# Re-laid SBUF placement of the FFN ring, weight slots, g_rows and y_sb, with a second matmul order in the down projection

A Trainium2 kernel in raw Bass, reviewed for correctness before it was run.

## The reference

~~~python
import numpy as np
import jax
import jax.numpy as jnp
def _softmax(x, axis=-1):
    return jax.nn.softmax(x, axis=axis)
def _gelu(x):
    return jax.nn.gelu(x, approximate=True)
def _silu(x):
    return jax.nn.silu(x)
def _sigmoid(x):
    return jax.nn.sigmoid(x)
def _layernorm(x, axis=-1, eps=1e-05):
    m = jnp.mean(x, axis=axis, keepdims=True)
    v = jnp.var(x, axis=axis, keepdims=True)
    return (x - m) / jnp.sqrt(v + eps)
def _scatter_add(tgt, idx, src, axis=0):
    return tgt.at[idx].add(src)
def _segment_sum(src, seg, n):
    return jax.ops.segment_sum(src, seg, n)
kernel_name = 'mk_adaln_d1_jaxref_r4_1923bd'
def setup_inputs(seed: int=0):
    np.random.seed(seed)
    _w = jnp.asarray
    def _L0_attn_setup():
        import jax, jax.numpy as jnp
        import numpy as np
        D = 256
        HS = 128
        NKV = 2
        def apply_rope(x):
            d = x.shape[-1]
            T = x.shape[-2]
            positions = jnp.arange(0, d, 2, dtype=jnp.float32)
            theta = 10000.0 ** (-2.0 * positions / d)
            angles = jnp.arange(T, dtype=jnp.float32)[:, None] * theta[None, :]
            cos, sin = (jnp.cos(angles), jnp.sin(angles))
            xr = x.reshape(x.shape[:-1] + (d // 2, 2))
            out = jnp.stack([xr[..., 0] * cos - xr[..., 1] * sin, xr[..., 1] * cos + xr[..., 0] * sin], axis=-1)
            return out.reshape(x.shape)
        key = jax.random.key(seed)
        k1, k2, k3, k4, k5 = jax.random.split(key, 5)
        B, T = (4, 512)
        x = jax.random.normal(k1, (B, T, D), dtype=jnp.float32)
        s = 1.0 / np.sqrt(D)
        Wq = jax.random.normal(k2, (NKV, HS, D), dtype=jnp.float32) * s
        Wk = jax.random.normal(k3, (HS, D), dtype=jnp.float32) * s
        Wv = jax.random.normal(k4, (HS, D), dtype=jnp.float32) * s
        Wo = jax.random.normal(k5, (D, NKV * HS), dtype=jnp.float32) * (1.0 / np.sqrt(NKV * HS))
        return {'x': x, 'Wq': Wq, 'Wk': Wk, 'Wv': Wv, 'Wo': Wo}
    _L0_attn_in = _L0_attn_setup()
    def _L0_ffn_setup():
        import jax, jax.numpy as jnp
        import numpy as np
        MAX_THRESHOLD = 0.125
        key = jax.random.key(seed)
        ks = jax.random.split(key, 5)
        B, S, D, FF, E = (2, 512, 256, 1024, 8)
        sd = 1.0 / np.sqrt(D)
        sf = 1.0 / np.sqrt(FF)
        return {'inputs': jax.random.normal(ks[0], (B, S, D), dtype=jnp.float32), 'Wg': jax.random.normal(ks[1], (D, E), dtype=jnp.float32) * sd, 'bg': jnp.zeros((E,), dtype=jnp.float32), 'Wt': jax.random.normal(ks[2], (D, 1), dtype=jnp.float32) * sd, 'bt': jnp.zeros((1,), dtype=jnp.float32), 'W1': jax.random.normal(ks[3], (E, D, FF), dtype=jnp.float32) * sd, 'b1': jnp.zeros((E, FF), dtype=jnp.float32), 'W2': jax.random.normal(ks[4], (E, FF, D), dtype=jnp.float32) * sf, 'b2': jnp.zeros((E, D), dtype=jnp.float32)}
    _L0_ffn_in = _L0_ffn_setup()
    _L0_c = _w((lambda *s: np.random.randn(*s).astype(np.float32) * 0.05)(2, 256))
    _L0_wmod = _w((lambda *s: np.random.randn(*s).astype(np.float32) * 0.05)(256, 6 * 256) * 256 ** (-0.5))
    _d = {'L0_attn_x': _L0_attn_in['x'], 'L0_attn_Wq': _L0_attn_in['Wq'], 'L0_attn_Wk': _L0_attn_in['Wk'], 'L0_attn_Wv': _L0_attn_in['Wv'], 'L0_attn_Wo': _L0_attn_in['Wo'], 'L0_ffn_Wg': _L0_ffn_in['Wg'], 'L0_ffn_bg': _L0_ffn_in['bg'], 'L0_ffn_Wt': _L0_ffn_in['Wt'], 'L0_ffn_bt': _L0_ffn_in['bt'], 'L0_ffn_W1': _L0_ffn_in['W1'], 'L0_ffn_b1': _L0_ffn_in['b1'], 'L0_ffn_W2': _L0_ffn_in['W2'], 'L0_ffn_b2': _L0_ffn_in['b2'], 'L0_c': _L0_c, 'L0_wmod': _L0_wmod}
    _x0 = _d['L0_attn_x']
    _d['L0_attn_x'] = jax.random.normal(jax.random.fold_in(jax.random.key(seed), 1), (2, 2048, 256), dtype=_x0.dtype)
    del _x0
    return _d
def reference(L0_attn_x, L0_attn_Wq, L0_attn_Wk, L0_attn_Wv, L0_attn_Wo, L0_ffn_Wg, L0_ffn_bg, L0_ffn_Wt, L0_ffn_bt, L0_ffn_W1, L0_ffn_b1, L0_ffn_W2, L0_ffn_b2, L0_c, L0_wmod):
    def _L0_attn_ref(x, Wq, Wk, Wv, Wo):
        import jax, jax.numpy as jnp
        import numpy as np
        D = 256
        HS = 128
        NKV = 2
        def apply_rope(x):
            d = x.shape[-1]
            T = x.shape[-2]
            positions = jnp.arange(0, d, 2, dtype=jnp.float32)
            theta = 10000.0 ** (-2.0 * positions / d)
            angles = jnp.arange(T, dtype=jnp.float32)[:, None] * theta[None, :]
            cos, sin = (jnp.cos(angles), jnp.sin(angles))
            xr = x.reshape(x.shape[:-1] + (d // 2, 2))
            out = jnp.stack([xr[..., 0] * cos - xr[..., 1] * sin, xr[..., 1] * cos + xr[..., 0] * sin], axis=-1)
            return out.reshape(x.shape)
        B, T, _ = x.shape
        k = apply_rope(x @ Wk.T)
        v = x @ Wv.T
        q = jnp.einsum('btd,hkd->bhtk', x, Wq)
        q = apply_rope(q)
        scale = HS ** (-0.5)
        scores = jnp.einsum('bhtk,bsk->bhts', q, k) * scale
        causal = jnp.tril(jnp.ones((T, T), dtype=bool))
        scores = jnp.where(causal, scores, -jnp.inf)
        w = jax.nn.softmax(scores, axis=-1)
        out = jnp.einsum('bhts,bsk->bhtk', w, v)
        out = out.transpose(0, 2, 1, 3).reshape(B, T, NKV * HS)
        return out @ Wo.T
    def _L0_ffn_ref(inputs, Wg, bg, Wt, bt, W1, b1, W2, b2):
        import jax, jax.numpy as jnp
        import numpy as np
        MAX_THRESHOLD = 0.125
        x = inputs.reshape(-1, inputs.shape[-1])
        gate = jax.nn.softmax(x @ Wg + bg, axis=-1)
        thr = jax.nn.sigmoid(x @ Wt + bt) * MAX_THRESHOLD
        adapted = gate - thr
        mask = (adapted >= 0).astype(x.dtype)
        w = adapted * mask
        s = jnp.sum(w, axis=-1, keepdims=True)
        s = jnp.where(s == 0, jnp.ones_like(s), s)
        w = w / s
        h = jax.nn.gelu(jnp.einsum('td,edf->etf', x, W1) + b1[:, None, :])
        eo = jnp.einsum('etf,efd->etd', h, W2) + b2[:, None, :]
        out = jnp.einsum('te,etd->td', w, eo)
        return out.reshape(inputs.shape)
    x = L0_attn_x
    mod = (_silu(L0_c) @ L0_wmod).reshape(L0_c.shape[0], 6, 1, -1)
    sa, ca, ga, sb, cb, gb = (mod[:, 0], mod[:, 1], mod[:, 2], mod[:, 3], mod[:, 4], mod[:, 5])
    ga = (2 * (ga >= 0) - 1) * jnp.maximum(jnp.abs(ga), 0.25)
    gb = (2 * (gb >= 0) - 1) * jnp.maximum(jnp.abs(gb), 0.25)
    h = _layernorm(x, axis=-1) * (1 + ca) + sa
    x = x + ga * _L0_attn_ref(h, L0_attn_Wq, L0_attn_Wk, L0_attn_Wv, L0_attn_Wo)
    h = _layernorm(x, axis=-1) * (1 + cb) + sb
    x = x + gb * _L0_ffn_ref(h, L0_ffn_Wg, L0_ffn_bg, L0_ffn_Wt, L0_ffn_bt, L0_ffn_W1, L0_ffn_b1, L0_ffn_W2, L0_ffn_b2)
    return x
_drawn_inputs = setup_inputs
def setup_inputs(seed=0):
    import zlib
    import numpy as np
    out = dict(_drawn_inputs(seed))
    spreads = {'L0_ffn_bg': (0.0, 0.8), 'L0_ffn_b1': (0.0, 0.758), 'L0_ffn_b2': (0.0, 0.514)}
    factors = {'L0_ffn_Wt': 3.948}
    for name, (base, spread) in spreads.items():
        noise = np.random.default_rng([zlib.crc32(name.encode()), seed]).standard_normal(out[name].shape)
        drawn = base * np.exp(spread * noise) if base else spread * noise
        out[name] = jnp.asarray(drawn.astype(out[name].dtype))
    for name, factor in factors.items():
        out[name] = (out[name] * factor).astype(out[name].dtype)
    return out
~~~

## The kernel before

This version passed the check below.

Parts that the change does not touch are left out, as marked.

~~~python
from contextlib import ExitStack
import concourse.bass as bass
from concourse import mybir
F32 = mybir.dt.float32
F32R = mybir.dt.float32r
ALU = mybir.AluOpType
ACT = mybir.ActivationFunctionType
AX_X = mybir.AxisListType.X
P = 128
B, T, D = 2, 2048, 256
HS, NH = 128, 2
E, FF = 8, 1024
KD = D // P
NT = T // P
TILES = B * NT
FT = FF // P
UNIT = 4
UTOK = UNIT * P
UNITS = TILES // UNIT
QKV = (NH + 2) * HS
ROT = (NH + 1) * HS
SCALE = float(HS) ** -0.5
EPS = 1e-5
HUGE = 3.0e38
NG = E + 1
MAX_THRESHOLD = 0.125
GT = NT // 2
PAIRS = 2
FS = FT // 2
GROUPS = B * E * PAIRS * FS
SLOTS = 4
RING = 5
SPLIT_STEPS = 12
COLS_WIDE, GATE_WIDE = 32, 4
LEAD = 14
AHEAD, BEHIND = 4, 2
XS, PBUF, SUM_SLOTS = 8, 2, 4
QS = 3
SPLIT_FROM = 2
WHOLE_SLOTS = 2
SPLIT_SLOTS = 3
EARLY = 2 * SPLIT_FROM
QUARTERS = TILES // 4
COS_FIRST = 4
S_BANKS, T_BANKS, M_BANKS = 2, 3, 2
FIRST_FILL = 11
FILL_UNTIL, FILL_SHARE, FILL_NS = 40000, 0.8, 215
G1_STEPS, G2_STEPS, WO_STEPS = 2, 12, (4, 3, 4)
RSTD_STEPS = 6
XA_DVE = 4
# ... lines 51 to 55 left out
SEQ = tile_order()
POS = {bt: i for i, bt in enumerate(SEQ)}
BATCH = [b for b, _ in SEQ]
TIME = [t for _, t in SEQ]
QUARTER_ENDS = [POS[n // 4, n % 4 * 4 + 3] for n in range(QUARTERS)]
QUARTER_ORDER = sorted(range(QUARTERS), key=lambda n: QUARTER_ENDS[n])
LAST_OLD = max(POS[0, t] for t in range(NT))
LATE = {("Y", TILES - 1, 0), ("xb", TILES - 1, 0), ("bT", TILES - 1, 0), ("norm", TILES - 1 + BEHIND, 0),
        ("rstd", TILES - 1 + BEHIND, 0), ("gate", QUARTERS - 1, 0), ("G1", B - 1, 0), ("G2", B - 1, 0)}
SPLIT_PHASES = (1650, 1350, 1600, 2400, 1500)
SUM_NAMES = ("T1", "T2", "T4", "T3")
PRE = (("rows", 0), ("gates", 0), ("cols", 0), ("rows", 1), ("gates", 1))
PRE_AFTER = (None, 0, 2, 3, 4)
# ... lines 69 to 100 left out
STAGES = stages_by_kind()
AT = {stage: n + 1 for stages in STAGES.values() for n, stage in enumerate(stages)}
TOTAL = {kind: len(stages) for kind, stages in STAGES.items()}
def ring(stages, slots):
    slot = {stage: n % slots for n, stage in enumerate(stages)}
    return slot, {stage: stages[n - slots] if n >= slots else None for n, stage in enumerate(stages)}
def is_split(g):
    return g >= SPLIT_FROM
WHOLE_SLOT, WHOLE_BEFORE = ring([s for s in STAGES["T"] if not is_split(s[2])], WHOLE_SLOTS)
SPLIT_SLOT, SPLIT_BEFORE = ring([s for s in STAGES["T"] if is_split(s[2])], SPLIT_SLOTS)
PT_SLOT, PT_BEFORE = {**WHOLE_SLOT, **SPLIT_SLOT}, {**WHOLE_BEFORE, **SPLIT_BEFORE}
LOADED = {("x", i, 0, "SP"): t for i, t in enumerate((3900.0, 6500.0, 10600.0, 11200.0, 15100.0, 15500.0, 15900.0, 16300.0))}
# ... lines 113 to 217 left out
PATIENCE = {
# ... lines 219 to 227 left out
PASS_ON = {"PE": 260, "ACT": 120, "DVE": 120, "POOL": 130, "SP": 0}
T_READER = {"T": "ACT", "aT": "DVE", "bT": "ACT"}
M_READER = {"qkv": "ACT", "Y": "DVE", "rotT": "DVE", "gate": "DVE"}
# ... lines 231 to 239 left out
def order_stages(patience):
# ... lines 241 to 252 left out
    while heads:
# ... lines 254 to 276 left out
        ends[(*stage, engine)] = free[engine] = start + length
        orders[engine].append(stage)
        if banks:
            last_in[banks][turn[banks] % len(last_in[banks])] = stage
# ... lines 281 to 285 left out
ORDER, ENDS = order_stages(PATIENCE)
def idle_fill():
    fill, free = {}, 1000.0
    for stage in ORDER["PE"]:
        length = next(n for engine, n, _ in parts_of(stage) if engine == "PE")
        gap = ENDS[(*stage, "PE")] - length - free
        free = ENDS[(*stage, "PE")]
        if free < FILL_UNTIL and gap > 600:
            fill[stage] = int(FILL_SHARE * gap / FILL_NS)
    return fill
FILL = idle_fill()
WEIGHTS_AT = min(i for i in range(TILES - 1) if ENDS["Y", i, 0, "DVE"] > ENDS["rope", TILES - 1, 0, "POOL"])
# ... lines 298 to 303 left out
T_BANK, T_BEFORE, T_LAST = turns(tuple(T_READER), T_BANKS)
M_BANK, M_BEFORE, M_LAST = turns(("pre", *M_READER), M_BANKS)
def adaln_block(nc, x, wqkvT, woT, wgt, bgt, w1, b1, w2, b2, c, wmod, cos, sin, ident, mask, out):
    xf = x.rearrange("b (t p) d -> p (b t) d", p=P)
    of = out.rearrange("b (t p) d -> p (b t) d", p=P)
    x1_dram = nc.dram_tensor("x1_scratch", [P, TILES, D], F32).ap()
    gT_dram = nc.dram_tensor("gates_scratch", [B, NT * E, P], F32).ap()
    outer = ExitStack()
    with outer:
        def sem(name):
            return outer.enter_context(nc.semaphore(name))
        def keep(name, shape, dt=F32):
            return outer.enter_context(nc.sbuf_tensor(name, shape, dt))
        banks = [outer.enter_context(nc.psum_tensor(f"bank{i}", [P, 512], F32)) for i in range(8)]
        h2f = keep("h2f", [P, B, PAIRS, KD, 2 * UTOK])
        ident_sb = keep("ident_sb", [P, P])
        gates = keep("gates", [P, TILES, E])
        out_gates = keep("out_gates", [P, B, D])
        b2_cols = keep("b2_cols", [P, E, KD])
        b1_cols = keep("b1_cols", [P, E * FT])
        def with_(stack):
            return lambda name, shape, dt=F32: stack.enter_context(nc.sbuf_tensor(name, shape, dt))
        A11, A12, A22, S1, S2, S3, S4 = range(7)
        B11, B21, B22, T1, T2, T3, T4 = range(7)
        SUMS = (T1, T2, T4, T3)
        RAW = ((B11, 0, 0), (B21, 1, 0), (B22, 1, 1))
        t_hi, t_lo, t_f32 = [], [], []
        def token_parts(p):
            t_hi.append(keep(f"t_hi{p}", [P, 7, UTOK], F32R))
            with ExitStack() as sums_:
                sums_.enter_context(nc.sbuf_tensor(f"t_skip{p}", [P, T1, UTOK], F32))
                t_f32.append(sums_.enter_context(nc.sbuf_tensor(f"t_f32_{p}", [P, 7 - T1, UTOK], F32)))
            t_lo.append(keep(f"t_lo{p}", [P, 7, UTOK], F32R))
        w1_hi, w1_lo, w2_both = [], [], []
        def weight_slot():
            i = len(w1_hi)
            w1_hi.append(keep(f"w1_hi{i}", [P, 7, P], F32R))
            w1_lo.append(keep(f"w1_lo{i}", [P, 7, P], F32R))
            w2_both.append(keep(f"w2_both{i}", [P, 2, 2, D], F32R))
        def keys_of(b, sb):
            return (sb(f"k{b}_hi", [P, T], F32R), sb(f"k{b}_lo", [P, T], F32R), sb(f"v{b}", [P, EARLY, HS]),
                    sb(f"v{b}_hi", [P, NT - EARLY, HS], F32R), sb(f"v{b}_lo", [P, NT - EARLY, HS], F32R))
        with ExitStack() as first:
            keys0 = keys_of(0, with_(first))
        token_parts(0)
        o_out = keep("o_out", [P, 2 * D])
        KEYS_MORE = 2 * T + (2 * NT - EARLY) * HS - (2 * 7 * UTOK + 2 * D)
        if KEYS_MORE > 0:
            keep("rest0", [P, KEYS_MORE])
        with ExitStack() as first:
            sb = with_(first)
            cos_sb, sin_sb = sb("cos_sb", [P, NT, HS // 2]), sb("sin_sb", [P, NT, HS // 2])
            rows = sb("rows", [P, B, 2, D])
# ... lines 357 to 359 left out
            qk = sb("qk", [P, ROT])
            rot_c, rot_s, rot = sb("rot_c", [P, ROT]), sb("rot_s", [P, ROT]), sb("rot", [P, ROT])
            idle = sb("idle", [P, P])
            mask_raw, mask_r, ident_r = sb("mask_raw", [P, P]), sb("mask_r", [P, P], F32R), sb("ident_r", [P, P], F32R)
        w1_raw = keep("w1_raw", [P, 2, KD, 2 * P])
        w2_raw = keep("w2_raw", [P, 2, 2, D])
        w_sums = keep("w_sums", [P, 4, P])
        for _ in range(2):
            weight_slot()
        with ExitStack() as first:
            probs = [with_(first)(f"probs{i}", [P, NH, T]) for i in range(PBUF)]
        wqkv_raw = probs[1][:, 0, 0:KD * QKV].rearrange("p (k n) -> p k n", k=KD)
        h_hi, h_lo = keep("h_hi", [P, RING, UTOK], F32R), keep("h_lo", [P, RING, UTOK], F32R)
        g_sb = keep("g_sb", [P, 2, UTOK])
        p1_u3, u2 = keep("p1_u3", [P, UTOK]), keep("u2", [P, UTOK])
        c_sb = keep("c_sb", [P, 2, UTOK])
        with ExitStack() as first:
            sb = with_(first)
            wmod_raw = sb("wmod_raw", [P, KD, 6 * D])
            s_rows = sb("s_rows", [P, KD, B, P])
            wo_size = sb("wo_size", [P, 2 * D])
            wo_raw = sb("wo_raw", [P, NH, D])
            attn_gates = sb("attn_gates", [P, B, D])
        with ExitStack() as first:
            keys1 = keys_of(1, with_(first))
        for _ in range(2, SLOTS):
            weight_slot()
        y_sb = keep("y_sb", [P, 2, KD, UTOK])
        if KEYS_MORE > 0:
            keep("rest1", [P, KEYS_MORE])
        k_hi, k_lo, v_sb, v_hi, v_lo = zip(keys0, keys1)
        with ExitStack() as first:
            sb = with_(first)
            pT = sb("pT", [P, WHOLE_SLOTS, 512])
            pT_hi, pT_lo = sb("pT_hi", [P, SPLIT_SLOTS, 512], F32R), sb("pT_lo", [P, SPLIT_SLOTS, 512], F32R)
            q_hi, q_lo = sb("q_hi", [P, QS, NH * P], F32R), sb("q_lo", [P, QS, NH * P], F32R)
            wo_hi, wo_lo = sb("wo_hi", [P, B, NH, D], F32R), sb("wo_lo", [P, B, NH, D], F32R)
            x_sb = sb("x_sb", [P, XS, D])
            x1_sb, y0_sb = sb("x1_sb", [P, 2, D]), sb("y0_sb", [P, D])
            xb = sb("xb", [P, 2, D])
            o_hi, o_lo = sb("o_hi", [P, NH * P], F32R), sb("o_lo", [P, NH * P], F32R)
            wgt_sb, bgt_sb, logits = sb("wgt_sb", [P, KD, GATE_WIDE * NG]), sb("bgt_sb", [P, NG]), sb("logits", [P, TILES, NG])
            weights = sb("weights", [P, NT, E])
            exp_z, row_a, row_b, thr_a, thr_b = (sb(n, [P, NT]) for n in ("exp_z", "row_a", "row_b", "thr_a", "thr_b"))
            c_cols = sb("c_cols", [P, KD, B])
            c_exp, c_sig, c_rec, s_cols = (sb(n, [P, KD, B]) for n in ("c_exp", "c_sig", "c_rec", "s_cols"))
            mod_cols = sb("mod_cols", [P, B, 2, KD])
            top, neg = sb("top", [P, 2, NH, 4]), sb("neg", [P, 2, NH])
            sums, rsums = sb("sums", [P, SUM_SLOTS, NH]), sb("rsums", [P, NH])
            stats, mv = sb("stats", [P, 2, 2, 6]), sb("mv", [P, 2, 2, 2])
            var_eps, ln_v, rs0, rs1, rs2, rs3, rstd = (sb(n, [P, 2, 2]) for n in (
                "var_eps", "ln_v", "rs0", "rs1", "rs2", "rs3", "rstd"))
            scaled_mean, less_mean = sb("scaled_mean", [P, 2]), sb("less_mean", [P, 2])
        less_max, exps = (o_out[:, B * P + n * P:B * P + (n + 1) * P].rearrange("p (t e) -> p t e", e=E) for n in range(2))
        token_parts(1)
        g_rows = keep("g_rows", [P, 2 * UTOK])
        x1_slabs = keep("x1_slabs", [P, 2, 2 * UTOK])
        og_cols, og_b2, g_cols = keep("og_cols", [P, KD]), keep("og_b2", [P, KD]), keep("g_cols", [P, GT])
        slabs = [x1_slabs[:, i, :].rearrange("p (t d) -> p t d", d=D) for i in range(2)] + [
            h2f[:, 0, 0, i, :].rearrange("p (t d) -> p t d", d=D) for i in range(2)]
        s_ld = [sem(f"s_ld{i}") for i in range(13)]
        (l_ident, l_c, l_wmod, l_wqkv, l_wo, l_cos, l_sin, l_mask, l_wgt, l_bgt, l_b1, l_wgates, l_wrows) = s_ld
        s_x = [sem(f"s_x{i}") for i in range(XS)]
        s_st = [sem(f"s_st{i}") for i in range(2)]
        s_pre_d, act_c, dve_idle = sem("s_pre_d"), sem("act_c"), sem("dve_idle")
        pe_pre, dve_pre, act_pre = sem("pe_pre"), sem("dve_pre"), sem("act_pre")
        act_wq, dve_wq, dve_wo = sem("act_wq"), sem("dve_wq"), sem("dve_wo")
        pe_S, pe_T, pe_PV = sem("pe_S"), sem("pe_T"), sem("pe_PV")
        pe_qkv, pe_rotT, pe_Y, pe_gate = sem("pe_qkv"), sem("pe_rotT"), sem("pe_Y"), sem("pe_gate")
        pe_aT, pe_bT = sem("pe_aT"), sem("pe_bT")
# ... lines 430 to 447 left out
        pe_prod, pe_down, pe_y = sem("pe_prod"), sem("pe_down"), sem("pe_y")
        act_p1, act_g, act_hi = sem("act_p1"), sem("act_g"), sem("act_hi")
        dve_u2, dve_u3, dve_c22 = sem("dve_u2"), sem("dve_u3"), sem("dve_c22")
        dve_c21, dve_c12, dve_lo = sem("dve_c21"), sem("dve_c12"), sem("dve_lo")
# ... lines 452 to 543 left out
        MADE = ("c11", "c22", "c21", "c12")
        USED = ("c11", "c21", "c22", "c12")
        WHERE = {"c11": (0, 0), "c12": (0, 1), "c21": (1, 0), "c22": (1, 1)}
# ... lines 547 to 552 left out
        LAST = B * E * PAIRS - 1
        TURNS = ([(0, p, i) for p in range(PAIRS) for i in range(FS)]
                 + [(1, p, i) for p in (1, 0) for i in range(FS)])
        PARTIAL_FROM = GROUPS - 7
        TURN_AT = {}
# ... lines 558 to 569 left out
        GATES_STORED = 12
        OG_AT = 20
        ADDED = TURNS.index((1, 1, FS - 1)) + 1
        SECOND_LOW = (T2, T3, T1, T4)
        with nc.Block() as block:
            @block.sync
            def _(sp):
# ... lines 577 to 606 left out
                sp.dma_start(b1_cols[:], b1).then_inc(l_b1, 16)
                sp.dma_start(b2_cols[:], b2.rearrange("e (k p) -> p e k", p=P), allow_slow_non_contiguous=True).then_inc(l_b2, 16)
                for i, (b, t) in enumerate(SEQ):
                    if i == WEIGHTS_AT:
# ... lines 611 to 619 left out
                    sp.dma_start(x1_dram[:, b * NT + t:b * NT + t + 1, :],
                                 x1_sb[:, i % 2:i % 2 + 1, :]).then_inc(s_st[i % 2], 16)
                    if ok(i + XS):
                        load_x(i + XS)
# ... lines 624 to 682 left out
            def _(pe):
# ... lines 684 to 722 left out
                def project(i, bank):
# ... lines 724 to 731 left out
                    last.then_inc(pe_Y, 1)
                def turn_tile(source, i, bank, turned_):
                    for k in range(KD):
                        last = nc.tensor.transpose(bank[:, k * P:(k + 1) * P], source[:, i % 2, k * P:(k + 1) * P],
# ... lines 736 to 865 left out
                def product(n, bank, a, b_, start, stop):
                    p, slot = parts(n)[2], slice_of(n) % SLOTS
                    hi, lo = w1_hi[slot][:, a, :], w1_lo[slot][:, a, :]
                    nc.tensor.matmul(bank, hi, t_hi[p][:, b_, :], start=start, stop=False, skip_group_check=True)
                    nc.tensor.matmul(bank, hi, t_lo[p][:, b_, :], start=False, stop=False, skip_group_check=True)
                    nc.tensor.matmul(bank, lo, t_hi[p][:, b_, :], start=False, stop=stop,
                                     skip_group_check=True).then_inc(pe_prod, 1)
                def tokens_ready(n, b_):
                    b, e, p, f = parts(n)
                    if e > 0 or f > 0:
                        return
                    if b == 0 and p == 0:
                        if b_ in (B11, B21, B22):
                            pe.wait_ge(*done(pool_traw, "traw", (B11, B21, B22).index(b_)))
                        else:
                            pe.wait_ge(*done(dve_low, "tlo", (T1, T2, T4, T3).index(b_)))
                    elif b == 0:
                        if b_ in (B11, B21, B22):
                            pe.wait_ge(pool_tlo, (B11, B21, B22).index(b_) + 1)
                        else:
                            pe.wait_ge(dve_tlo, (T2, T3, T1, T4).index(b_) + 1)
                    else:
                        pe.wait_ge(pool_tlo, (2 * b + p) * 3)
                        pe.wait_ge(dve_tlo, (2 * b + p) * 4)
                def down(n, name):
                    b, e, p, fs = parts(n)
                    f, u = WHERE[name]
                    slot, ring = slice_of(n) % SLOTS, tile_of(n, name) % RING
                    first = fs == 0 and name in ("c11", "c22")
                    last = fs == FS - 1 and name in ("c21", "c12")
                    before = n // FS - 1
                    pe.wait_ge(dve_lo, tile_of(n, name) + 1)
                    for k in range(KD):
                        if first and before >= 0:
                            pe.wait_ge(dve_evict, before * 4 + u * 2 + k + 1)
                        elif first and u == 0 and k == 0:
                            wait_t_read(T_LAST[2])
                            wait_m_read(M_LAST[0])
                        elif first and k == 0:
                            pe.wait_ge(*done(dve_x1, "Y", TILES - 1))
                            pe.wait_ge(*done(dve_O, "O", TILES - 1))
                        w_hi, w_lo = (w2_both[slot][:, f, i, k * P:(k + 1) * P] for i in range(2))
                        o = y_banks[u][k]
                        nc.tensor.matmul(o, w_hi, h_hi[:, ring, :], start=first, stop=False, skip_group_check=True)
                        nc.tensor.matmul(o, w_lo, h_hi[:, ring, :], start=False, stop=False, skip_group_check=True)
                        done_ = nc.tensor.matmul(o, w_hi, h_lo[:, ring, :], start=False, stop=last,
                                                 skip_group_check=True)
                        if last and k == 0:
                            done_.then_inc(pe_y, 1)
                    done_.then_inc(pe_down, 1)
                def turned(source, bank, tiles, made_by):
                    for i, t in enumerate(tiles):
                        for k in range(KD):
                            last = nc.tensor.transpose(bank[:, i * D + k * P:i * D + (k + 1) * P],
                                                       source[:, k, t * P:(t + 1) * P], ident_sb[:])
                    last.then_inc(made_by, 1)
                def turn(n):
                    k = TURN_AT[n]
                    b, p, u, half, r = turn_source(k)
                    pe.wait_ge(dve_u2, min(n + 1, GROUPS))
                    pe.wait_ge(pool_acc, adds_before(r, u) + 1)
                    turned(acc_of(b, p, u), bank_b, (2 * half, 2 * half + 1), pe_turn)
# ... lines 928 to 930 left out
                def between(n):
                    if n in TURN_AT:
                        turn(n)
                    if n not in (GATES0_AT, LATE_TURN_AT, LATE_GATE_AT, GATES1_AT):
                        return
                    pe.wait_ge(dve_u2, n + 1)
# ... lines 937 to 958 left out
                for n in range(GROUPS + 1):
                    up = n < GROUPS
                    if up:
# ... lines 962 to 965 left out
                        if n > 0:
                            pe.wait_ge(act_hi, tile_of(n - 1, "c11") + 1)
                        else:
                            pe.wait_ge(dve_M, TOTAL["M"])
                        product(n, bank_a, A11, B11, True, False)
                        if n == 0:
                            wait_m_read(M_LAST[1])
# ... lines 973 to 1012 left out
                    else:
                        pe.wait_ge(act_last, 2)
                        for i, bank in enumerate((bank_a, bank_g)):
                            if i == 0:
                                pe.wait_ge(act_hi, tile_of(GROUPS - 1, "c11") + 1)
                            else:
                                pe.wait_ge(dve_c21, GROUPS)
# ... lines 1020 to 1037 left out
            def _(act):
# ... lines 1039 to 1056 left out
                def normalise_x1(i):
# ... lines 1058 to 1062 left out
                    nc.scalar.activation(xb[:, i % 2, :], x1_sb[:, i % 2, :], ACT.Identity, scale=rstd[:, slot, 1:2],
                                         bias=less_mean[:, slot:slot + 1]).then_inc(act_xb, 1)
                def gate_exps(i):
                    act.wait_ge(*done(dve_G1, "G1", i, 0, G1_STEPS))
# ... lines 1067 to 1069 left out
                for stage in ORDER["ACT"]:
# ... lines 1071 to 1143 left out
                    elif kind == "traw":
                        if i == 0:
                            act.wait_ge(*old_keys_read)
                        part, k, u = RAW[i]
                        nc.scalar.activation(t_hi[0][:, part, :], h2f[:, 0, 0, k, u * UTOK:(u + 1) * UTOK],
                                             ACT.Copy).then_inc(act_raw, 1)
                    elif kind == "tsum":
                        act.wait_ge(*done(dve_sum, "tsum", i))
                        nc.scalar.activation(t_hi[0][:, SUMS[i], :], t_f32[0][:, SUMS[i] - T1, :],
                                             ACT.Copy).then_inc(act_sum, 1)
                def hidden(n, name, source):
                    e, f = parts(n)[1], 2 * parts(n)[3] + WHERE[name][0]
                    m = tile_of(n, name)
                    bias = b1_cols[:, e * FT + f:e * FT + f + 1]
                    if m >= 2:
                        act.wait_ge(dve_lo, m - 1)
                    nc.scalar.activation(g_sb[:, m % 2, :], source, ACT.Gelu_apprx_tanh, bias=bias).then_inc(act_g, 1)
                    if m >= RING:
                        before = m - RING
                        act.wait_ge(pe_down, used(before // 4, MADE[before % 4]) + 1)
                    nc.scalar.activation(h_hi[:, m % RING, :], source, ACT.Gelu_apprx_tanh, bias=bias).then_inc(act_hi, 1)
                def cast_tokens(n):
                    b, e, p, f = parts(n + FS)
                    if n + FS >= GROUPS or e > 0:
                        return
                    k = 2 * b + p - 1
                    x = h2f[:, b, p, :, :]
                    if f == (b == 0):
                        if b > 0:
                            act.wait_ge(pe_prod, 7 * (n + FS - E * PAIRS * FS + (E - 1) * PAIRS * FS + FS))
                        nc.scalar.activation(t_hi[p][:, B11, :], x[:, 0, 0:UTOK], ACT.Copy).then_inc(act_traw, 1)
                        nc.scalar.activation(t_hi[p][:, B21:B22 + 1, :], x[:, 1, :].rearrange(
                            "p (u n) -> p u n", u=2), ACT.Copy).then_inc(act_traw, 1)
                    elif b == 0 and f > 1:
                        for part in ((T2,), (T3, T1, T4))[f - 2]:
                            act.wait_ge(dve_tsum, SUMS.index(part) + 1)
                            nc.scalar.activation(t_hi[p][:, part, :], t_f32[p][:, part - T1, :],
                                                 ACT.Copy).then_inc(act_tsum, 1)
                    elif b > 0 and f < FS - 1:
                        for i, part in enumerate((T1, T3) if f == 1 else (T2, T4)):
                            act.wait_ge(dve_tsum, k * 4 + 2 * f + i - 1)
# ... lines 1185 to 1214 left out
                for u, k in ((0, 0), (0, 1), (1, 0)):
# ... lines 1216 to 1219 left out
                    else:
                        act.wait_ge(pe_down, used(GROUPS - 1, "c21") + 1)
                    nc.scalar.activation(y_sb[:, u, k, :], y_banks[u][k], ACT.Identity, scale=og_cols[:, k:k + 1],
                                         bias=og_b2[:, k:k + 1]).then_inc(act_last, 1)
            @block.vector
            def _(dve):
                made = [0]
                def step(ins):
                    made[0] += 1
                    ins.then_inc(s_pre_d, 1)
                    dve.wait_ge(s_pre_d, made[0])
                nc.vector.memset(idle[:], 0.0).then_inc(dve_idle, 1)
                dve.wait_ge(act_c, 1)
# ... lines 1233 to 1281 left out
                def residual(i, bank):
# ... lines 1283 to 1291 left out
                    if i >= 2:
                        dve.wait_ge(*done(act_xb, "xb", i - 2))
                    dve.wait_ge(s_st[i % 2], i // 2 * 16 + 16)
                    nc.vector.scalar_tensor_tensor(x1_sb[:, i % 2, :], bank[:, D:2 * D], rsums[:, 1:2],
                                                   y0_sb[:], ALU.mult, ALU.add).then_inc(dve_x1, 1)
# ... lines 1297 to 1316 left out
                for stage in ORDER["DVE"]:
# ... lines 1318 to 1383 left out
                    elif kind == "T":
# ... lines 1385 to 1387 left out
                        nc.vector.tensor_tensor(pT_lo[:, slot, 0:n], tr_ps[T_BANK[stage]][:, 0:n],
                                                pT_hi[:, slot, 0:n].bitcast(F32), ALU.subtract).then_inc(dve_T, 1)
                    elif kind == "qkv":
                        b, n = BATCH[i], TIME[i] - EARLY
# ... lines 1392 to 1432 left out
                    elif kind == "tsum":
# ... lines 1434 to 1438 left out
                        x = h2f[:, 0, 0, :, :]
                        b11, b12, b21, b22 = (x[:, k, u * UTOK:(u + 1) * UTOK] for k in range(KD) for u in range(2))
                        t = t_f32[0]
                        plus, minus = ((b12, b11), (b22, t[:, 0, :]), (b21, t[:, T2 - T1, :]), (b22, b12))[i]
                        nc.vector.tensor_tensor(t[:, SUMS[i] - T1, :], plus, minus, ALU.subtract).then_inc(dve_sum, 1)
                    elif kind == "tlo":
                        dve.wait_ge(*done(act_sum, "tsum", i))
                        dve.wait_ge(*done(dve_sum, "tsum", min(i + 1, 3)))
                        nc.vector.tensor_tensor(t_lo[0][:, SUMS[i], :], t_f32[0][:, SUMS[i] - T1, :],
                                                t_hi[0][:, SUMS[i], :].bitcast(F32), ALU.subtract).then_inc(dve_low, 1)
                def low(n, name):
                    m = tile_of(n, name)
                    dve.wait_ge(act_g, m + 1)
                    dve.wait_ge(act_hi, m + 1)
                    nc.vector.tensor_tensor(h_lo[:, m % RING, :], g_sb[:, m % 2, :], h_hi[:, m % RING, :].bitcast(F32),
                                            ALU.subtract).then_inc(dve_lo, 1)
                def evict(n, u):
                    b, e, p, f = parts(n)
                    r = n // FS
                    dve.wait_ge(l_g, (r + 1) * 16)
                    if e > 0:
                        if adds_before(r, u) > 1:
                            dve.wait_ge(pool_acc, adds_before(r, u) - 1)
                    elif b + p == 0:
                        dve.wait_ge(act_raw, TOTAL["traw"])
                        dve.wait_ge(pool_traw, TOTAL["traw"])
                        dve.wait_ge(dve_sum, TOTAL["tsum"])
                    else:
                        dve.wait_ge(pool_tlo, (2 * b + p) * 3)
                        dve.wait_ge(act_traw, (2 * b + p) * 2)
                    to = acc_of(b, p, u) if e == 0 else y_sb[:, u, :, :]
                    for k in range(KD):
                        if k == 0:
                            dve.wait_ge(pe_y, r * 2 + u + 1)
                        else:
                            dve.wait_ge(pe_down, used(n, "c21" if u == 0 else "c12") + 1)
                        nc.vector.scalar_tensor_tensor(to[:, k, :], y_banks[u][k], b2_cols[:, e, k:k + 1],
                                                       g_rows[:, u * UTOK:(u + 1) * UTOK], ALU.add,
                                                       ALU.mult).then_inc(dve_evict, 1)
                def out_gate_columns():
                    dve.wait_ge(*done(dve_G2, "G2", B - 1, 0, G2_STEPS))
                    nc.vector.tensor_copy(g_cols[:], gates[:, NT + GT:2 * NT, E - 1]).then_inc(dve_og, 1)
                    own = o_out[:, B * P:B * P + D].rearrange("p (k n) -> p k n", k=KD)
# ... lines 1482 to 1487 left out
                def add_last(n, bank):
# ... lines 1489 to 1494 left out
                    last.then_inc(dve_out, 1)
                def scaled(to, bank, b, done_):
                    nc.vector.tensor_tensor(to.rearrange("p (t d) -> p t d", d=D),
                                            bank.rearrange("p (t d) -> p t d", d=D),
                                            out_gates[:, b:b + 1, :].broadcast_to([P, 2, D]),
                                            ALU.mult).then_inc(done_, 1)
                def turn(n):
                    k = TURN_AT[n]
# ... lines 1503 to 1508 left out
                def sum_tokens(n):
                    b, e, p, f = parts(n + FS)
                    if n + FS >= GROUPS or e > 0:
                        return
                    k = 2 * b + p - 1
# ... lines 1514 to 1522 left out
                    if f == 0:
                        nc.vector.tensor_tensor(t(T1), x[:, 0, UTOK:2 * UTOK], x[:, 0, 0:UTOK],
                                                ALU.subtract).then_inc(dve_tsum, 1)
                        nc.vector.tensor_tensor(t(T3), x[:, 1, UTOK:2 * UTOK], x[:, 0, UTOK:2 * UTOK],
                                                ALU.subtract).then_inc(dve_tsum, 1)
                    else:
                        dve.wait_ge(dve_tsum, k * 4 + 1)
                        nc.vector.tensor_tensor(t(T2), x[:, 1, UTOK:2 * UTOK], t(T1),
                                                ALU.subtract).then_inc(dve_tsum, 1)
                        dve.wait_ge(dve_tsum, k * 4 + 3)
                        nc.vector.tensor_tensor(t(T4), x[:, 1, 0:UTOK], t(T2), ALU.subtract).then_inc(dve_tsum, 1)
                def second_sums(*names):
                    x, t = h2f[:, 0, 1, :, :], lambda part: t_f32[1][:, part - T1, :]
# ... lines 1536 to 1573 left out
                for n in range(GROUPS + 1):
# ... lines 1575 to 1594 left out
                    if ups:
# ... lines 1596 to 1604 left out
                        if n > 0:
                            dve.wait_ge(act_hi, tile_of(n - 1, "c12") + 1)
                        nc.vector.tensor_tensor(c_sb[:, 0, :], bank_h, p1_u3[:], ALU.add).then_inc(dve_c22, 1)
                        dve.wait_ge(pe_prod, 7 * n + 6)
                        if n > 0:
                            dve.wait_ge(act_hi, tile_of(n - 1, "c21") + 1)
                        nc.vector.tensor_tensor(c_sb[:, 1, :], bank_g, u2[:], ALU.add).then_inc(dve_c21, 1)
                    if ends and ups:
# ... lines 1613 to 1621 left out
                    if ups:
                        dve.wait_ge(pe_prod, 7 * n + 7)
                        dve.wait_ge(act_hi, tile_of(n, "c22") + 1)
                        nc.vector.tensor_tensor(c_sb[:, 0, :], bank_h, u2[:], ALU.add).then_inc(dve_c12, 1)
                    if ups:
# ... lines 1627 to 1644 left out
            def _(pool):
# ... lines 1646 to 1650 left out
                def inverse_root(i):
# ... lines 1652 to 1654 left out
                    nc.gpsimd.tensor_tensor(rs1[:, slot, :], rs0[:, slot, :], rs0[:, slot, :],
                                            ALU.mult).then_inc(pool_ln, 1)
                    pool.wait_ge(*made(1))
                    nc.gpsimd.tensor_tensor(rs2[:, slot, :], rs1[:, slot, :], var_eps[:, slot, :],
                                            ALU.mult).then_inc(pool_ln, 1)
                    wait_alone(pool, made(2))
                    nc.gpsimd.tensor_scalar(rs3[:, slot, :], rs2[:, slot, :], -0.5, 1.5, ALU.mult,
                                            ALU.add).then_inc(pool_ln, 1)
                    pool.wait_ge(*made(3))
                    nc.gpsimd.tensor_tensor(rstd[:, slot, :], rs0[:, slot, :], rs3[:, slot, :],
                                            ALU.mult).then_inc(pool_ln, 1)
                    pool.wait_ge(*made(4))
                    if ok(i - BEHIND - 2):
                        pool.wait_ge(*done(act_xb, "xb", i - BEHIND - 2))
                    nc.gpsimd.tensor_tensor(scaled_mean[:, slot:slot + 1], mv[:, slot, 1, 0:1], rstd[:, slot, 1:2],
                                            ALU.mult).then_inc(pool_ln, 1)
                    wait_alone(pool, made(5))
                    nc.gpsimd.tensor_scalar(less_mean[:, slot:slot + 1], scaled_mean[:, slot:slot + 1], -1.0, None,
                                            ALU.mult).then_inc(pool_ln, 1)
                for stage in ORDER["POOL"]:
                    kind, i, g = stage
                    if kind == "rope":
# ... lines 1677 to 1684 left out
                        for to, table, made in ((rot_c, cos_sb, pool_cos), (rot_s, sin_sb, pool_sin)):
                            nc.gpsimd.tensor_tensor(half(to), half(qk), table[:, t:t + 1, :].broadcast_to(
                                [P, 2 * (NH + 1), HS // 2]), ALU.mult).then_inc(made, 1)
                        turned = lambda a, eo: a[:].rearrange("p (h e i) -> p h e i", e=2, i=HS // 2)[:, :, eo, :]
                        pool.wait_ge(*done(pool_cos, "rope", i))
# ... lines 1690 to 1740 left out
                def add(r):
# ... lines 1742 to 1744 left out
                    for u in range(2):
                        acc = acc_of(b, p, u)
                        pool.wait_ge(dve_evict, r * 4 + u * 2 + 2)
                        if e > 1:
                            pool.wait_ge(pool_acc, adds_before(r - PAIRS, u) + 1)
                        for k in range(KD):
                            for half in (slice(0, UTOK // 2), slice(UTOK // 2, UTOK)):
# ... lines 1752 to 1777 left out
def kernel(L0_attn_x, L0_attn_Wq, L0_attn_Wk, L0_attn_Wv, L0_attn_Wo, L0_ffn_Wg, L0_ffn_bg, L0_ffn_Wt, L0_ffn_bt,
# ... lines 1779 to 1782 left out
    A = np.asarray
# ... lines 1784 to 1808 left out
    args = [nc.dram_tensor(n, a.shape, mybir.dt.from_np(a.dtype), kind="ExternalInput").ap()
            for n, a in arrays.items()]
    args.append(nc.dram_tensor("out_dram", (B, T, D), F32, kind="ExternalOutput").ap())
# ... lines 1812 to 1815 left out
~~~

## The change

The change sets the on-chip addresses of the FFN working set more deliberately. Each `h_hi`/`h_lo` ring slot becomes its own tensor behind a chosen pad, later weight slots and the second token part get pads, and `g_rows` and `y_sb` trade regions. The layout is pinned by `rows_end` and `keys_end`, so buffers that share space with the attention phase keep their boundaries. For odd experts the down projection also alternates its two output banks within each of the three precision passes, and a store wait protects the new home of `y_sb`.

~~~diff
--- before.py
+++ after.py
@@ -30,8 +30,14 @@
 GROUPS = B * E * PAIRS * FS
 SLOTS = 4
 RING = 5
 SPLIT_STEPS = 12
+SLOT_SKIP = (0, 0, 96, 120)
+RING_SKIP = {"h_hi": (16, 112, 8, 8, 24), "h_lo": (96, 112, 8, 8, 24)}
+RING_MORE = (0, 0, 0, 4, 0)
+TOKENS_SKIP = 16
+PROBS_ROWS = 8192
+KEYS_ROWS = 7680
 COLS_WIDE, GATE_WIDE = 32, 4
 LEAD = 14
 AHEAD, BEHIND = 4, 2
 XS, PBUF, SUM_SLOTS = 8, 2, 4
@@ -336,11 +342,19 @@
             t_lo.append(keep(f"t_lo{p}", [P, 7, UTOK], F32R))
         w1_hi, w1_lo, w2_both = [], [], []
         def weight_slot():
             i = len(w1_hi)
+            if SLOT_SKIP[i] > 0:
+                keep(f"w_skip{i}", [P, SLOT_SKIP[i]])
             w1_hi.append(keep(f"w1_hi{i}", [P, 7, P], F32R))
             w1_lo.append(keep(f"w1_lo{i}", [P, 7, P], F32R))
             w2_both.append(keep(f"w2_both{i}", [P, 2, 2, D], F32R))
+        def ring_slots(name):
+            made = []
+            for i in range(RING):
+                keep(f"{name}_skip{i}", [P, RING_SKIP[name][i]])
+                made.append(keep(f"{name}{i}", [P, RING_MORE[i] + UTOK], F32R)[:, RING_MORE[i]:RING_MORE[i] + UTOK])
+            return made
         def keys_of(b, sb):
             return (sb(f"k{b}_hi", [P, T], F32R), sb(f"k{b}_lo", [P, T], F32R), sb(f"v{b}", [P, EARLY, HS]),
                     sb(f"v{b}_hi", [P, NT - EARLY, HS], F32R), sb(f"v{b}_lo", [P, NT - EARLY, HS], F32R))
         with ExitStack() as first:
@@ -368,26 +382,32 @@
             weight_slot()
         with ExitStack() as first:
             probs = [with_(first)(f"probs{i}", [P, NH, T]) for i in range(PBUF)]
         wqkv_raw = probs[1][:, 0, 0:KD * QKV].rearrange("p (k n) -> p k n", k=KD)
-        h_hi, h_lo = keep("h_hi", [P, RING, UTOK], F32R), keep("h_lo", [P, RING, UTOK], F32R)
+        rows_end = nc.sbuf_base + 4 * PROBS_ROWS
+        keys_end = rows_end + 4 * KEYS_ROWS
+        h_hi, h_lo = ring_slots("h_hi"), ring_slots("h_lo")
         g_sb = keep("g_sb", [P, 2, UTOK])
         p1_u3, u2 = keep("p1_u3", [P, UTOK]), keep("u2", [P, UTOK])
         c_sb = keep("c_sb", [P, 2, UTOK])
+        rows_left = (rows_end - nc.sbuf_base) // 4
         with ExitStack() as first:
             sb = with_(first)
+            if rows_left > 0:
+                sb("rows_left0", [P, rows_left])
             wmod_raw = sb("wmod_raw", [P, KD, 6 * D])
             s_rows = sb("s_rows", [P, KD, B, P])
             wo_size = sb("wo_size", [P, 2 * D])
             wo_raw = sb("wo_raw", [P, NH, D])
             attn_gates = sb("attn_gates", [P, B, D])
         with ExitStack() as first:
+            if rows_left > 0:
+                with_(first)("rows_left1", [P, rows_left])
             keys1 = keys_of(1, with_(first))
         for _ in range(2, SLOTS):
             weight_slot()
-        y_sb = keep("y_sb", [P, 2, KD, UTOK])
-        if KEYS_MORE > 0:
-            keep("rest1", [P, KEYS_MORE])
+        g_rows = keep("g_rows", [P, 2 * UTOK])
+        keep("rest1", [P, (keys_end - nc.sbuf_base) // 4])
         k_hi, k_lo, v_sb, v_hi, v_lo = zip(keys0, keys1)
         with ExitStack() as first:
             sb = with_(first)
             pT = sb("pT", [P, WHOLE_SLOTS, 512])
@@ -410,11 +430,12 @@
             var_eps, ln_v, rs0, rs1, rs2, rs3, rstd = (sb(n, [P, 2, 2]) for n in (
                 "var_eps", "ln_v", "rs0", "rs1", "rs2", "rs3", "rstd"))
             scaled_mean, less_mean = sb("scaled_mean", [P, 2]), sb("less_mean", [P, 2])
         less_max, exps = (o_out[:, B * P + n * P:B * P + (n + 1) * P].rearrange("p (t e) -> p t e", e=E) for n in range(2))
+        keep("tokens_skip", [P, TOKENS_SKIP])
         token_parts(1)
-        g_rows = keep("g_rows", [P, 2 * UTOK])
         x1_slabs = keep("x1_slabs", [P, 2, 2 * UTOK])
+        y_sb = keep("y_sb", [P, 2, KD, UTOK])
         og_cols, og_b2, g_cols = keep("og_cols", [P, KD]), keep("og_b2", [P, KD]), keep("g_cols", [P, GT])
         slabs = [x1_slabs[:, i, :].rearrange("p (t d) -> p t d", d=D) for i in range(2)] + [
             h2f[:, 0, 0, i, :].rearrange("p (t d) -> p t d", d=D) for i in range(2)]
         s_ld = [sem(f"s_ld{i}") for i in range(13)]
@@ -886,8 +907,14 @@
                             pe.wait_ge(dve_tlo, (T2, T3, T1, T4).index(b_) + 1)
                     else:
                         pe.wait_ge(pool_tlo, (2 * b + p) * 3)
                         pe.wait_ge(dve_tlo, (2 * b + p) * 4)
+                def passes(slot, f, ring, u, k, first, last):
+                    w_hi, w_lo = (w2_both[slot][:, f, i, k * P:(k + 1) * P] for i in range(2))
+                    o = y_banks[u][k]
+                    nc.tensor.matmul(o, w_hi, h_hi[ring], start=first, stop=False, skip_group_check=True)
+                    nc.tensor.matmul(o, w_lo, h_hi[ring], start=False, stop=False, skip_group_check=True)
+                    return nc.tensor.matmul(o, w_hi, h_lo[ring], start=False, stop=last, skip_group_check=True)
                 def down(n, name):
                     b, e, p, fs = parts(n)
                     f, u = WHERE[name]
                     slot, ring = slice_of(n) % SLOTS, tile_of(n, name) % RING
@@ -903,16 +930,18 @@
                             wait_m_read(M_LAST[0])
                         elif first and k == 0:
                             pe.wait_ge(*done(dve_x1, "Y", TILES - 1))
                             pe.wait_ge(*done(dve_O, "O", TILES - 1))
-                        w_hi, w_lo = (w2_both[slot][:, f, i, k * P:(k + 1) * P] for i in range(2))
-                        o = y_banks[u][k]
-                        nc.tensor.matmul(o, w_hi, h_hi[:, ring, :], start=first, stop=False, skip_group_check=True)
-                        nc.tensor.matmul(o, w_lo, h_hi[:, ring, :], start=False, stop=False, skip_group_check=True)
-                        done_ = nc.tensor.matmul(o, w_hi, h_lo[:, ring, :], start=False, stop=last,
-                                                 skip_group_check=True)
+                        if e % 2 == 0 or last:
+                            done_ = passes(slot, f, ring, u, k, first, last)
                         if last and k == 0:
                             done_.then_inc(pe_y, 1)
+                    if e % 2 == 1 and not last:
+                        for n_pass in range(3):
+                            for k in range(KD):
+                                w = w2_both[slot][:, f, n_pass == 1, k * P:(k + 1) * P]
+                                done_ = nc.tensor.matmul(y_banks[u][k], w, h_lo[ring] if n_pass == 2 else h_hi[ring],
+                                                         start=first and n_pass == 0, stop=False, skip_group_check=True)
                     done_.then_inc(pe_down, 1)
                 def turned(source, bank, tiles, made_by):
                     for i, t in enumerate(tiles):
                         for k in range(KD):
@@ -1160,9 +1189,9 @@
                     nc.scalar.activation(g_sb[:, m % 2, :], source, ACT.Gelu_apprx_tanh, bias=bias).then_inc(act_g, 1)
                     if m >= RING:
                         before = m - RING
                         act.wait_ge(pe_down, used(before // 4, MADE[before % 4]) + 1)
-                    nc.scalar.activation(h_hi[:, m % RING, :], source, ACT.Gelu_apprx_tanh, bias=bias).then_inc(act_hi, 1)
+                    nc.scalar.activation(h_hi[m % RING], source, ACT.Gelu_apprx_tanh, bias=bias).then_inc(act_hi, 1)
                 def cast_tokens(n):
                     b, e, p, f = parts(n + FS)
                     if n + FS >= GROUPS or e > 0:
                         return
@@ -1449,9 +1478,9 @@
                 def low(n, name):
                     m = tile_of(n, name)
                     dve.wait_ge(act_g, m + 1)
                     dve.wait_ge(act_hi, m + 1)
-                    nc.vector.tensor_tensor(h_lo[:, m % RING, :], g_sb[:, m % 2, :], h_hi[:, m % RING, :].bitcast(F32),
+                    nc.vector.tensor_tensor(h_lo[m % RING], g_sb[:, m % 2, :], h_hi[m % RING].bitcast(F32),
                                             ALU.subtract).then_inc(dve_lo, 1)
                 def evict(n, u):
                     b, e, p, f = parts(n)
                     r = n // FS
@@ -1465,8 +1494,11 @@
                         dve.wait_ge(dve_sum, TOTAL["tsum"])
                     else:
                         dve.wait_ge(pool_tlo, (2 * b + p) * 3)
                         dve.wait_ge(act_traw, (2 * b + p) * 2)
+                    if r == PAIRS and u == 0:
+                        for s in s_st:
+                            dve.wait_ge(s, TILES // 2 * 16 + 16)
                     to = acc_of(b, p, u) if e == 0 else y_sb[:, u, :, :]
                     for k in range(KD):
                         if k == 0:
                             dve.wait_ge(pe_y, r * 2 + u + 1)
~~~

## The check

The check is the build for the chip, then a run in the instruction-level simulator with its race detector on. The run must end, and the outputs must be finite and agree with the reference within bounds. The ways it can end:

A. it passes
B. a data race: two accesses to the same memory (SBUF, PSUM or DRAM) that nothing orders, a PSUM bank conflict among them
C. a semaphore race: a wait that different increments can meet, or an increment or clear that is not ordered with a wait and can change what the wait sees
D. deadlock or hang: instructions wait on each other for ever, whether the build finds the cycle, the simulator stops, or the run times out
E. NaN or inf turns up in an output or on the way
F. wrong values: finite, but they differ from the reference by more than the check allows
G. a read of memory that was never written or still holds another tile's data, or an access out of bounds
H. the build refuses the kernel: no space, an operand or instruction that the hardware rules do not allow, or a check of the builder such as low-precision accumulation
I. the chip stops the program with an error

## The review, before the run

**Layout, in 4-byte words per partition.** The persistent tensors `h2f` to `b1_cols` take 9168. `token_parts(0)` plus `o_out` take 7680, which equals keys0. `w1_raw`, `w2_raw`, `w_sums` and two slots take 8192. `probs` therefore starts at 25040 and ends at 33232, which is `rows_end`. `keys_end` is 33232 + 7680 = 40912.

**The FFN block over `probs`.** Before, two rings of 2560, `g_sb` 1024, `p1_u3` and `u2` 512 each and `c_sb` 1024 summed to exactly 8192. The new skips add 168 for `h_hi` and 248 for `h_lo`, and `RING_MORE` adds 4 per ring. The block is at least 8616 words, or 8624 if allocations round to 32 bytes.

`rows_left` is therefore about -424 to -432. Both `if rows_left > 0` guards are false, and nothing moves the pointer back.

**keys1 (least trusted).** `keys_of(1, ...)` starts at the real pointer, about 33664, not at `rows_end`. Its size is 2048+2048+512+1536+1536 = 7680, so it ends near 41344.

After it is released, slots 2 and 3 with skips (5848) and `g_rows` (1024) reach about 40536. `rest1` then pads by about 376 to `keys_end` = 40912.

The next allocation is `pT`, at 40912. The last 424–432 words of keys1 therefore lie under `pT` slot 0. Those words are the tail of `v1_lo`: the end of time tile 12 and all of tiles 13, 14 and 15 of batch 1.

**Are both live at once?** Yes. `pT` holds the unsplit transposed probabilities (g < 2), and every query tile writes it through a ring of `WHOLE_SLOTS = 2`. Later batch-1 tiles use it after the qkv stage has filled `v_lo[1]`. PE reads that `v_lo` for the late key tiles.

The `pT` writer is ordered by `WHOLE_BEFORE` against the previous user of the slot, and by its wait on `pe_T` against what PE issued before its own transposes. That covers an early-key PV, not a late-key PV reading `v1_lo` that PE issues after those transposes. The next tile's `pT` write can thus meet PE's `v1_lo` read. The `v_lo` write for a coming tile likewise has no visible reason to wait for the PV that reads `pT`, since before the change the two were disjoint. Even where timing orders them, probabilities would replace the low half of V.

**Capacity.** The attention block after 40912 takes about 12296 words and ends near 53208, under the 53248 words (208 KiB) that the Trainium skill's SBUF page gives. The FFN side ends near 52216. It fits.

**`y_sb`.** It now covers the tail of `x_sb`, `x1_sb`, `y0_sb`, `xb` and part of `o_hi`. Its first write is at r = 2. The added wait `TILES // 2 * 16 + 16` = 272 matches an initial 16 plus 16 stores per semaphore. PE readers are ordered through `pe_y`. Safe.

**`g_rows`.** It now lies over the end of keys1, so its first load must follow the last PV. The SP lines are not shown, which leaves a small second doubt.

**Ring hazards.** ACT still waits on `pe_down` of tile m - RING before rewriting `h_hi`, and PE waits on `dve_lo`. Slot indices are unchanged. Safe.

**`down`.** For odd experts both evict waits run in the k loop before any pass. `last` still takes `passes`, so `pe_y` fires once on k = 0 and `done_` is always bound. `pe_down` still increments once per call. Each `y_banks[u][k]` gets one start and one stop. Safe.

**Indexing.** `n_pass == 1` passes a bool as an index. It is probably read as 0 or 1, with a small build risk.

**Numerics.** Each bank keeps the same three products, so the FFN sums are unchanged.

Chances: A 0.07, B 0.77, C 0.01, D 0.01, E 0.01, F 0.07, G 0.01, H 0.05, I 0.00.

Forecast: B

## The result

The version failed with a data race.

~~~text
RaceCondition: Single-core race (core 0)
WRITE(v1_lo) without proper synchronization with prior op READ(pT) which is PE instruction #1783, but this WRITE is only synchronized with PE instructions through #1766.
Prior Instruction I-3182 :  PE Matmult wait:S[dve_V]>=18 out=[dt.float32@bank7_set:[[512, 128], [1, 256]]] in=[dt.float32@pT_set:[[1024, 128], [1, 256]], dt.float32@v1_set:[[512, 128], [1, 128]]] start_tensor_calc=True stop_tensor_calc=False tile_size=(128, 128) tile_position=(0, 0) 
Current Instruction I-17613 : DVE TensorTensor wait:S[act_V]>=29 out=[dt.float32r@v1_lo_set+1024:[[1536, 128], [1, 128]]] in=[dt.float32@bank6_set+384:[[512, 128], [1, 128]], dt.float32@v1_hi_set+1024:[[1536, 128], [1, 128]]] op=AluOpType.subtract  update:S[dve_V]++1
~~~

## The repair

A later version passed the same check. Against the failing version:

~~~diff
--- before.py
+++ after.py
@@ -382,35 +382,35 @@
             weight_slot()
         with ExitStack() as first:
             probs = [with_(first)(f"probs{i}", [P, NH, T]) for i in range(PBUF)]
         wqkv_raw = probs[1][:, 0, 0:KD * QKV].rearrange("p (k n) -> p k n", k=KD)
         rows_end = nc.sbuf_base + 4 * PROBS_ROWS
         keys_end = rows_end + 4 * KEYS_ROWS
         h_hi, h_lo = ring_slots("h_hi"), ring_slots("h_lo")
         g_sb = keep("g_sb", [P, 2, UTOK])
         p1_u3, u2 = keep("p1_u3", [P, UTOK]), keep("u2", [P, UTOK])
-        c_sb = keep("c_sb", [P, 2, UTOK])
         rows_left = (rows_end - nc.sbuf_base) // 4
         with ExitStack() as first:
             sb = with_(first)
             if rows_left > 0:
                 sb("rows_left0", [P, rows_left])
             wmod_raw = sb("wmod_raw", [P, KD, 6 * D])
             s_rows = sb("s_rows", [P, KD, B, P])
             wo_size = sb("wo_size", [P, 2 * D])
             wo_raw = sb("wo_raw", [P, NH, D])
             attn_gates = sb("attn_gates", [P, B, D])
         with ExitStack() as first:
             if rows_left > 0:
                 with_(first)("rows_left1", [P, rows_left])
             keys1 = keys_of(1, with_(first))
         for _ in range(2, SLOTS):
             weight_slot()
+        c_sb = keep("c_sb", [P, 2, UTOK])
         g_rows = keep("g_rows", [P, 2 * UTOK])
         keep("rest1", [P, (keys_end - nc.sbuf_base) // 4])
         k_hi, k_lo, v_sb, v_hi, v_lo = zip(keys0, keys1)
         with ExitStack() as first:
             sb = with_(first)
             pT = sb("pT", [P, WHOLE_SLOTS, 512])
             pT_hi, pT_lo = sb("pT_hi", [P, SPLIT_SLOTS, 512], F32R), sb("pT_lo", [P, SPLIT_SLOTS, 512], F32R)
             q_hi, q_lo = sb("q_hi", [P, QS, NH * P], F32R), sb("q_lo", [P, QS, NH * P], F32R)
             wo_hi, wo_lo = sb("wo_hi", [P, B, NH, D], F32R), sb("wo_lo", [P, B, NH, D], F32R)
~~~

## Which parts matter

Each of these was run through the same check:

- only the part of the repair at lines 408 to 408 (from `g_rows = keep("g_rows", [P, 2 * UTOK])`) of the failing version: was refused by the build ("ValueError: Tensor name 'c_sb' already used (TensorDebugInfo(tensor_name='c_sb', format='NHC', shape=VecI64([128, 2, 512]))) /   line 1845, in kernel: adaln_block(nc, *args) /   line 408, in adaln_block: c_sb = keep("c_sb", [P, 2, UTOK])")

## Why

The fault is one of addresses. `keys_of(1, ...)` starts past `rows_end`, so the end of `v1_lo` runs past `keys_end` and into `pT`.

Count in 4-byte words per partition. `probs` begins at 25040, and `rows_end = nc.sbuf_base + 4 * PROBS_ROWS` is word 33232. `keys_end` is 7680 words later, at 40912. The FFN block from `h_hi` to `c_sb` used to fill the 8192 words exactly. `RING_SKIP` adds 168 and 248 words, and `RING_MORE` adds 4 to each ring. The block is now 8616 words, or 8624 if the allocator rounds to 32 bytes. `c_sb` therefore ends at about 33656 and crosses `rows_end` by 424 to 432 words.

`rows_left` is negative, so `if rows_left > 0:` skips its pad and says nothing. `keys1` starts at about 33656 and ends at about 41336. When its scope closes, only the persistent tensors move the pointer. `keep("rest1", [P, (keys_end - nc.sbuf_base) // 4])` fills from their end up to 40912, and `pT` begins there. Nothing compares the end of `keys1` with `keys_end`.

The message fits these numbers. Its offsets are in elements, since `bank6_set+384` is the V part after `ROT` = 384 columns. `v1_lo_set+1024` is then the ninth block of 128, time tile 4 + 8 = 12. `v1_lo` starts at `keys1` + 6144, about 39800, so the write covers about 40824 to 40952. It overlaps the first 40 words of `pT`, or 48 with rounding. The matmul reads `pT` from offset 0 over 256 columns, so it covers those words.

The order is missing because the two buffers were not meant to share memory. The DVE subtract reads bank6, and the one wait printed on it is `act_V>=29`. The report says it is synchronised with PE only through #1766. The matmul that reads `pT` is PE #1783, later on PE, and the write does not wait for it.

The repair deletes `c_sb` from before `rows_left` and allocates it again after weight slots 2 and 3. The block shrinks by 1024 words, so `rows_left` becomes about 600 (592 with rounding). The pad `rows_left1` is now allocated and `keys1` spans exactly 33232 to 40912. `pT` stays at 40912. `g_rows` and `rest1` keep their addresses, because `c_sb` only moves to the other side of the slots.

This is a cure and does not merely silence the check: the two buffers no longer share a byte. `c_sb` now lies over the tail of `v1_hi` and the start of `v1_lo`, and the passing run reported no race between its use and theirs. The two changed lines are one move. The run with only the added line was refused for the duplicate name `c_sb`, so it says nothing about the race. The deletion alone was not run.

The `passes` split, the odd-expert order in `down`, the new place of `y_sb` and its `s_st` wait stay as they were in the repaired version, so they are not the cause.

The evidence does not settle whether the excess is 424 or 432 words. Nor does it show the other meetings in the shared range, such as a `pT` write against a read of `v1_lo`, because the report names one pair.

## On a chip

It would probably do harm on a chip: the DVE write can replace probabilities in `pT` before the matmul reads them, and later `pT` writes can replace the low part of batch 1's V, so attention would be wrong with no error raised. This rests on the shared addresses in the code and on the Trainium skill's architecture page, which calls unsynchronised access to the same memory by independent engines a real hazard; no chip run is shown.

## The review in hindsight

The review found the fault and chose the right letter. The deciding step was to sum the FFN block, get "about -424 to -432" for `rows_left`, and follow the skipped guard to `keys1` and then to `pT`.

It named both directions of the conflict. The reported one is its second: "The `v_lo` write for a coming tile likewise has no visible reason to wait for the PV that reads `pT`". Its estimate that the overlap begins at "the end of time tile 12" matches the reported offset 1024.

One small slip concerns `y_sb`. The review says it covers "part of `o_hi`", but by the same count it covers all of `o_hi` and the first 16 words or so of `o_lo`. This did not affect the result. Its doubt about `g_rows` is closed by the repaired version, which passed with `g_rows` at the same address.

## What to carry to other kernels

When scoped tensors share addresses with persistent ones, recompute the end of each alternative after any size or pad is added, and compare it with the start of whatever follows. A pad taken only `if` the space left is positive hides an overrun, so check that the figure is not negative. Padding up to a fixed boundary from the persistent pointer does not prove that the released scope also ended before that boundary. Two buffers that were disjoint will usually have no semaphore between them, so even a small overlap can appear as a race.
